# A change to a kernel

A Trainium2 kernel in Tile for eight cores. Each change is traced through the code before it is run; then its result is given, and at the end why.

## The inputs

From the reference program:

~~~python
kernel_name = 'mk_prb_d1_jaxref_r4_2cd30c'
def setup_float32(seed: int=0):
    np.random.seed(seed)
    _w = jnp.asarray
    def _L0_attn_setup():
        import jax, jax.numpy as jnp
        import numpy as np
        NUM_HEADS = 16
        HIDDEN = 256
        HEAD_DIM = HIDDEN // NUM_HEADS
        B, L = (1, 512)
        key = jax.random.key(0)
        ks = jax.random.split(key, 5)
        scale = 1.0 / np.sqrt(HIDDEN)
        x = jax.random.normal(ks[0], (B, L, HIDDEN), dtype=jnp.float32)
        Wq = jax.random.normal(ks[1], (HIDDEN, HIDDEN), dtype=jnp.float32) * scale
        Wk = jax.random.normal(ks[2], (HIDDEN, HIDDEN), dtype=jnp.float32) * scale
        Wv = jax.random.normal(ks[3], (HIDDEN, HIDDEN), dtype=jnp.float32) * scale
        Wo = jax.random.normal(ks[4], (HIDDEN, HIDDEN), dtype=jnp.float32) * scale
        return {'x': x, 'Wq': Wq, 'Wk': Wk, 'Wv': Wv, 'Wo': Wo}
    _L0_attn_in = _L0_attn_setup()
    def _L0_ffn_setup():
        import jax, jax.numpy as jnp
        import numpy as np
        B, S, H, I, E, TOP_K = (1, 512, 256, 512, 8, 2)
        key = jax.random.key(0)
        ks = jax.random.split(key, 6)
        x = jax.random.normal(ks[0], (B, S, H), dtype=jnp.float32)
        Wr = jax.random.normal(ks[1], (H, E), dtype=jnp.float32) * (1.0 / np.sqrt(H))
        br = jnp.zeros((E,), dtype=jnp.float32)
        W1 = jax.random.normal(ks[2], (E, H, I), dtype=jnp.float32) * (1.0 / np.sqrt(H))
        W3 = jax.random.normal(ks[3], (E, H, I), dtype=jnp.float32) * (1.0 / np.sqrt(H))
        W2 = jax.random.normal(ks[4], (E, I, H), dtype=jnp.float32) * (1.0 / np.sqrt(I))
        return {'x': x, 'Wr': Wr, 'br': br, 'W1': W1, 'W3': W3, 'W2': W2}
    _L0_ffn_in = _L0_ffn_setup()
    _d = {'L0_attn_x': _L0_attn_in['x'], 'L0_attn_Wq': _L0_attn_in['Wq'], 'L0_attn_Wk': _L0_attn_in['Wk'], 'L0_attn_Wv': _L0_attn_in['Wv'], 'L0_attn_Wo': _L0_attn_in['Wo'], 'L0_ffn_Wr': _L0_ffn_in['Wr'], 'L0_ffn_br': _L0_ffn_in['br'], 'L0_ffn_W1': _L0_ffn_in['W1'], 'L0_ffn_W3': _L0_ffn_in['W3'], 'L0_ffn_W2': _L0_ffn_in['W2']}
    _x0 = _d['L0_attn_x']
    _d['L0_attn_x'] = jax.random.normal(jax.random.fold_in(jax.random.key(0), 1), (8, 1024, 256), dtype=_x0.dtype)
    del _x0
    return _d
def setup_inputs():
    return {k: jnp.asarray(v).astype(jnp.bfloat16) for k, v in setup_float32(0).items()}
~~~

## The kernel

This version passes the check below. Parts that the changes do not touch are left out, as marked.

~~~python
from contextlib import ExitStack
from concourse import bass, mybir
from concourse.libnrt import (
    TRN2_NUM_CORES_PER_NODE,
    PhysicalAddress,
    get_dma_mask_from_physical,
    logical_to_physical_core_id,
)
from concourse.kernels.custom_comms.operand import DstId, remote_transfer
BF = mybir.dt.bfloat16
F32 = mybir.dt.float32
I32 = mybir.dt.int32
U32 = mybir.dt.uint32
ALU = mybir.AluOpType
ACT = mybir.ActivationFunctionType
AX = mybir.AxisListType
PSUM = bass.MemoryType.PSUM
P = 128
NT = 8
H = 256
# ... lines 21 to 29 stand in the diff
    return {"L0_attn_x": (("core_a", "core_b", "hbm"), None, None)}
def targets(node_id_4):
    phys_of = [logical_to_physical_core_id(lg, node_id_4, trn_type="TRN2") for lg in range(NODE)]
    out = {}
    for lg, ps in enumerate(phys_of):
        pd = phys_of[lg - lg % 8]
        out[ps] = (lg % 8, pd, get_dma_mask_from_physical(ps, pd))
    return out
def bc1(ap, n):
    return ap.unsqueeze(1).to_broadcast([ap.shape[0], n, ap.shape[1]])
def bc2(ap, n):
    return ap.unsqueeze(2).to_broadcast([ap.shape[0], ap.shape[1], n])
class Kernel:
    def __init__(self, tc, ins, out):
        self.tc, self.nc, self.ins, self.out = tc, tc.nc, ins, out
    def iota(self, name, dtype, pattern, base, mul=0):
        n = 1
        for _, k in pattern:
            n *= k
        t = self.cst.tile([P, n], dtype, name=name)
        self.nc.gpsimd.iota(t[:], pattern=pattern, base=base, channel_multiplier=mul,
                            allow_small_or_imprecise_dtypes=True)
        return t
    def load(self):
        nc, ins, big = self.nc, self.ins, self.big
# ... lines 55 to 67 left out
        self.w1, self.w3, self.w2 = [], [], []
        self.wa = big.tile([P, 5, 6, 512], BF, name="wa", tag="wa")
        self.wb = big.tile([P, 3, 6, 512], BF, name="wb")
        self.load_pair(0)
    def load_pair(self, pr, after=None):
        nc, tc, ins = self.nc, self.tc, self.ins
        for e in (2 * pr, 2 * pr + 1):
            w = self.wa[:, e] if e < 5 else self.wb[:, e - 5]
            a, b, c = w[:, 0:2], w[:, 2:4], w[:, 4:6].rearrange("p a (b h) -> p (a b) h", h=H)
            for t, n in ((a, "W1"), (b, "W3"), (c, "W2")):
                i = nc.sync.dma_start(out=t, in_=ins["L0_ffn_" + n][e].rearrange("(c p) i -> p c i", p=P))
                if after is not None:
                    tc.add_manual_dep(i.ins, after.ins.name, mybir.DependencyInfo(
                        mybir.DependencyClass.Sync, mybir.DependencyReason.DATA), reason="leave the DMA queues free")
            self.w1.append(a)
            self.w3.append(b)
            self.w2.append(c)
    def constants(self):
        nc, cst = self.nc, self.cst
        V, G = nc.vector, nc.gpsimd
        self.eps = cst.tile([P, 1], F32, name="eps")
        V.memset(self.eps[:], 1e-5)
        warm = cst.tile([P, 1], F32, name="warm")
        nc.scalar.activation(warm[:], self.eps[:], ACT.Sqrt)
        self.ident = cst.tile([P, P], BF, name="ident")
        V.memset(self.ident[:], 1.0)
        G.affine_select(out=self.ident[:], in_=self.ident[:], pattern=[[1, P]], compare_op=ALU.is_equal,
                        fill=0.0, base=0, channel_multiplier=-1)
        self.ones = cst.tile([P, P], BF, name="ones")
        V.memset(self.ones[:], 1.0)
        self.before = cst.tile([P, P], BF, name="before")
        V.memset(self.before[:], 1.0)
# ... lines 100 to 109 stand in the diff
        self.p1 = self.iota("p1", F32, [[0, 1]], 1, 1)
        self.mask = cst.tile([P, C], BF, name="mask")
        V.memset(self.mask[:], 1.0)
        for a in range(2):
            G.affine_select(out=self.mask[C * a:C * a + C, :], in_=self.mask[C * a:C * a + C, :], pattern=[[1, C]],
                            compare_op=ALU.is_ge, fill=0.0, base=0, channel_multiplier=-1)
        self.bd = cst.tile([P, 8, 17], BF, name="bd")
        V.memset(self.bd[:], 1.0)
        G.affine_select(out=self.bd[:], in_=self.bd[:], pattern=[[-16, 8], [0, 17]], compare_op=ALU.is_ge,
                        fill=0.0, base=0, channel_multiplier=1)
        G.affine_select(out=self.bd[:], in_=self.bd[:], pattern=[[16, 8], [0, 17]], compare_op=ALU.is_ge,
                        fill=0.0, base=15, channel_multiplier=-1)
        pi = cst.tile([P, 1], I32, name="pi")
        G.iota(pi[:], pattern=[[0, 1]], base=0, channel_multiplier=1)
        par = cst.tile([P, 1], I32, name="par")
        V.tensor_scalar(out=par[:], in0=pi[:], scalar1=16, scalar2=None, op0=ALU.bitwise_and)
        self.parity = cst.tile([P, 2], F32, name="parity")
        V.tensor_scalar(out=self.parity[:, 0:1], in0=par[:], scalar1=0.0, scalar2=None, op0=ALU.is_equal)
        V.tensor_scalar(out=self.parity[:, 1:2], in0=par[:], scalar1=0.0, scalar2=None, op0=ALU.not_equal)
    def bank(self, shape, dtype, name, tag="a"):
        return self.ps.tile(shape, dtype, name=name, tag=tag, bufs={"a": 3, "py": 2, "at": 2}[tag])
    def route(self):
        nc, big, sm = self.nc, self.big, self.sm
        V, x = nc.vector, self.x
        st = sm.tile([P, NT, 6], F32, name="st")
        mv = self.mv = sm.tile([P, NT, 2], F32, name="mv")
        xT = big.tile([P, 2, 2, 512], BF, name="xT", tag="xT_o")
# ... lines 137 to 144 left out
        for kc in range(2):
# ... lines 146 to 160 left out
        t0 = sm.tile([P, 8, 8], F32, name="t0")
        t1 = sm.tile([P, 8, 8], F32, name="t1")
        V.tensor_tensor(out=t0[:], in0=bc2(mv[:, :, 0], 8), in1=bc1(cs[:], 8), op=ALU.mult)
        V.tensor_tensor(out=t1[:], in0=bc2(sd[:], 8), in1=bc1(self.br[:], 8), op=ALU.mult)
        V.tensor_tensor(out=t0[:], in0=t0[:], in1=t1[:], op=ALU.subtract)
        L = sm.tile([P, 8, 8], F32, name="L")
        V.tensor_tensor(out=L[:], in0=lp[:, 0:8, :], in1=t0[:], op=ALU.subtract)
        rstd = self.rstd = sm.tile([P, NT], F32, name="rstd")
        V.reciprocal(rstd[:], sd[:])
        top = sm.tile([P, 8, 8], F32, name="top")
        idx = sm.tile([P, 8, 8], U32, name="idx")
        for j in range(NT):
            V.max(out=top[:, j, :], in_=L[:, j, :])
        for j in range(NT):
            V.max_index(out=idx[:, j, :], in_max=top[:, j, :], in_values=L[:, j, :])
# ... lines 176 to 199 stand in the diff
        ri = sm.tile([P, 16], I32, name="ri")
        rf = sm.tile([P, 16], F32, name="rf")
        V.tensor_scalar(out=bi[:], in0=si[:], scalar1=7, scalar2=None, op0=ALU.logical_shift_right)
        V.tensor_scalar(out=ri[:], in0=si[:], scalar1=127, scalar2=None, op0=ALU.bitwise_and)
        ohR = sm.tile([P, 16, P], BF, name="ohR")
        ohB = sm.tile([P, 16, NB], BF, name="ohB")
        V.tensor_tensor(out=ohB[:], in0=self.iota_b[:].rearrange("p (k b) -> p k b", b=NB), in1=bc2(bi[:], NB),
                        op=ALU.is_equal)
        rv = sm.tile([P, 3, 16, NB], BF, name="rv")
        V.tensor_scalar(out=rv[:, 0], in0=ohB[:], scalar1=self.p1[:], scalar2=None, op0=ALU.mult)
        V.tensor_tensor(out=rv[:, 1], in0=ohB[:], in1=self.ct[:].rearrange("p (k b) -> p k b", b=NB), op=ALU.mult)
        V.tensor_copy(rf[:], ri[:])
        for k in range(16):
            (nc.gpsimd if k >= 13 else V).tensor_scalar(out=ohR[:, k, :], in0=self.iota_r[:], scalar1=rf[:, k:k + 1],
                                                        scalar2=None, op0=ALU.is_equal)
        tab = self.bank([P, NB], F32, "tab", "py")
        for k in range(16):
            for i in range(2):
                nc.tensor.matmul(tab[:], lhsT=ohR[:, k, :], rhs=rv[:, i, k], start=k + i == 0, stop=k + i == 16)
        self.dsti = sm.tile([P, NB], I32, name="dsti")
        V.tensor_scalar(out=self.dsti[:], in0=tab[:], scalar1=-1.0, scalar2=None, op0=ALU.add)
# ... lines 221 to 233 stand in the diff
            V.tensor_sub(dm[:], top[:, :, 1], top[:, :, 0])
            V.tensor_tensor(out=dm[:], in0=dm[:], in1=rstd[:], op=ALU.mult)
            self.exps = [nc.scalar.activation(dm[:], dm[:], ACT.Exp)]
            V.tensor_scalar(out=w[:, 0, :], in0=dm[:], scalar1=1.0, scalar2=None, op0=ALU.add)
            V.reciprocal(w[:, 0, :], w[:, 0, :])
            V.tensor_tensor(out=w[:, 1, :], in0=dm[:], in1=w[:, 0, :], op=ALU.mult)
            V.tensor_tensor(out=rv[:, 2], in0=ohB[:], in1=bc2(w[:].rearrange("p c t -> p (c t)"), NB), op=ALU.mult)
            tab = self.bank([P, NB], F32, "tabw", "py")
            for k in range(16):
                nc.tensor.matmul(tab[:], lhsT=ohR[:, k, :], rhs=rv[:, 2, k], start=k == 0, stop=k == 15)
            self.gw = sm.tile([P, NB], F32, name="gw")
            nc.scalar.copy(self.gw[:], tab[:])
    def xnorm(self):
        nc, big, sm = self.nc, self.big, self.sm
# ... lines 248 to 263 left out
        self.load_pair(1)
    def weights(self, i):
        nc = self.nc
        t = self.bank([P, 2, 2, H], BF, "pw", "at")
        for u in range(2):
            for ic in range(2):
                for oc in range(2):
                    nc.tensor.transpose(t[:, u, ic, oc * P:(oc + 1) * P],
                                        self.wraw[i + u][:, oc, ic * P:(ic + 1) * P], self.ident[:])
        s = self.big.tile([P, 2, 2, H], BF, name=f"wT{i}")
        with self.tc.issue_after(self.rooted.ins):
            nc.scalar.copy(s[:], t[:])
        return [s[:, 0], s[:, 1]]
# ... lines 277 to 283 stand in the diff
                for kc in range(2):
                    for j in range(4):
                        nc.tensor.transpose(t[:, kc, :].rearrange("p (J c i q) -> p J c i q", J=2, c=2, i=2)[:, j // 2, :, j % 2],
                                            self.xn[:, 4 * n + j, kc * P:(kc + 1) * P], self.ident[:])
            nc.scalar.copy(xnT[:, :, 512 * n:512 * n + 512], t[:])
        self.qk = [big.tile([P, 2, 1024], BF, name=f"qk{i}") for i in range(2)]
        for n in range(2):
            for i in range(2):
                for mc in range(2):
                    t = self.bank([P, 512], F32, "pq", "at" if mc else "a")
                    with tc.issue_after(self.ranked.ins):
# ... lines 295 to 305 stand in the diff
                        if n == 0:
                            nc.vector.tensor_tensor(out=dst, in0=e[:], in1=r[:], op=ALU.add)
                        else:
                            nc.vector.scalar_tensor_tensor(out=dst, in0=t[:], scalar=1.0, in1=e[:], op0=ALU.add,
                                                           op1=ALU.max)
    @staticmethod
    def tile_of(ap, J, c):
        return ap[:, (2 * J + c) * P:(2 * J + c + 1) * P]
    @staticmethod
    def chunk(n):
        return n - n % 4 + n % 4 // 2 + 2 * (n % 2)
    def project_v(self):
        nc, big = self.nc, self.big
# ... lines 319 to 324 left out
        for J in range(4):
# ... lines 326 to 332 left out
        self.qm = big.tile([P, 2, 16, 2, C], BF, name="qm")
        self.kt = big.tile([P, NT, H], BF, name="kt", tag="xn_kt")
        for n in range(2):
# ... lines 336 to 341 left out
            for u in range(4):
                for mc in range(2):
                    nc.tensor.transpose(t[:, u, mc * P:(mc + 1) * P], self.tile_of(self.qk[1][:, mc], 2 * n + u // 2, u % 2),
                                        self.ident[:])
            nc.scalar.copy(self.kt[:, 4 * n:4 * n + 4, :], t[:])
    def gather(self, sb):
        nc = self.nc
        g = self.wk.tile([P, H], BF, name="xg", bufs=8)
        nc.gpsimd.indirect_dma_start(out=g[:], out_offset=None, in_=self.xn_d[:, :],
                                     in_offset=bass.IndirectOffsetOnAxis(ap=self.srci[:, sb:sb + 1], axis=0))
        return g
    def scatter(self, t, sb):
        nc, tc = self.nc, self.tc
        y = self.wk.tile([P, H], BF, name="y", bufs=6)
        nc.scalar.activation(y[:], t[:], ACT.Copy, scale=self.gw[:, sb:sb + 1])
        i = nc.gpsimd.indirect_dma_start(out=self.y_d[:, :], out_offset=bass.IndirectOffsetOnAxis(
            ap=self.dsti[:, sb:sb + 1], axis=0), in_=y[:], in_offset=None, bounds_check=2047, oob_is_err=False)
# ... lines 359 to 459 stand in the diff
            bf, rf, now = f[:, 224:240], f[:, 240:256], f[:, 256:257]
            V.tensor_copy(si, slot)
            V.tensor_scalar(out=bi, in0=si, scalar1=7, scalar2=None, op0=ALU.logical_shift_right)
            V.tensor_scalar(out=ri, in0=si, scalar1=127, scalar2=None, op0=ALU.bitwise_and)
            V.tensor_copy(bf, bi)
            V.tensor_copy(rf, ri)
            for k in range(16):
                V.tensor_scalar(out=self.ohR[:, k, :], in0=self.iota_r[:], scalar1=rf[:, k:k + 1], scalar2=None,
# ... lines 468 to 473 left out
            with tc.For_i(0, n, 1):
# ... lines 475 to 497 left out
                px = self.bank([P, 2, P], BF, "pxx", "py")
# ... lines 499 to 510 left out
                for ic in range(4):
                    nc.tensor.matmul(t[:], lhsT=hT[:, ic], rhs=w2[:, ic], start=ic == 0, stop=ic == 3)
                nc.scalar.activation(y, t[:], ACT.Copy, scale=gw)
                nc.gpsimd.indirect_dma_start(out=self.y_d[:, :], out_offset=bass.IndirectOffsetOnAxis(ap=dsti, axis=0),
                                             in_=y, in_offset=None, bounds_check=2047, oob_is_err=False)
    def states(self):
        nc, ps = self.nc, self.ps
        kv = ps.tile([P, 2, 8, 17], F32, name="kv", tag="kv", bufs=1)
        self.state = self.big.tile([P, 15, 2, 8, 17], BF, name="state")
        for n in range(15):
            J, i, c = n // 4, n // 2 % 2, n % 2
            for mc in range(2):
                nc.tensor.matmul(kv[:, mc], lhsT=self.kt[:, 2 * J + c, mc * P:(mc + 1) * P],
                                 rhs=self.v[:, J, c, 8 * mc:8 * mc + 8, i, :], start=n == 0 and mc == 0,
# ... lines 525 to 553 stand in the diff
            for i in range(2):
                for c in range(2):
                    n = 4 * J + 2 * i + c
                    if n:
                        nc.tensor.matmul(o[C * c:C * c + C, i], lhsT=q[:, mc, self.chunk(n) * C:(self.chunk(n) + 1) * C],
# ... lines 559 to 565 stand in the diff
            V.tensor_scalar(out=rec[:], in0=o[:, :, :, 16], scalar1=1e-6, scalar2=None, op0=ALU.max)
            V.reciprocal(rec[:], rec[:])
            V.tensor_tensor(out=an[:, :, 8 * mc:8 * mc + 8], in0=o[:, :, :, 0:16],
                            in1=rec[:].unsqueeze(3).to_broadcast([P, 2, 8, 16]), op=ALU.mult)
        for i in range(2):
            t = self.bank([P, 384], F32, "pt", "py" if late else "at")
            tT = t[:, 256:384].bitcast(BF).rearrange("p (c q) -> p c q", c=2)
            af = an[:, i].rearrange("p h d -> p (h d)")
            for kc in range(2):
                nc.tensor.transpose(tT[:, kc, :], af[:, kc * P:(kc + 1) * P], self.ident[:])
            aT = wk.tile([P, 2, P], BF, name="aT", bufs=3)
            nc.scalar.copy(aT[:], tT)
# ... lines 578 to 594 stand in the diff
        self.big = stack.enter_context(tc.tile_pool(name="big", bufs=1))
        self.sm = stack.enter_context(tc.tile_pool(name="sm", bufs=1))
        self.wk = stack.enter_context(tc.tile_pool(name="wk", bufs=3))
        self.ps = stack.enter_context(tc.tile_pool(name="ps", bufs=1, space=PSUM))
        with tc.block(schedule_with_timeline_sim=True):
            self.load()
            self.constants()
# ... lines 602 to 623 stand in the diff
                rank, pd, mask = table[arm.pa.phys]
                pa = PhysicalAddress.from_phys(pd)
# ... lines 626 to 644 stand in the diff
~~~

## The check

Each version is built for the chip and then run in the instruction-level simulator with its race detector on. The run must end, and the outputs must be finite and agree with the reference within bounds. A version can fail by a data race, a semaphore race, a deadlock, NaN or inf, wrong values, a read of memory that it has not written, or a refusal by the build. The simulator fills memory that was never written with NaN and refuses most reads of bytes that still belong to an earlier tile. Tile gives a tile its slot at its first write; tiles of one tag take their slots in the order in which the code first writes them, while other ready work may be reordered; a deadlock over slots is found when the kernel is built.

## Change 1, to the kernel above

~~~diff
--- before.py
+++ after.py
@@ -21,9 +21,10 @@
 NH = 16
 NE = 8
 CAP = 320
+EARLY = 192
+HALF = 4
 NB = 20
 C = 64
-PIECES = 4
 NODE = TRN2_NUM_CORES_PER_NODE
 ENGINES = 16
 def input_shard_spec():
@@ -100,10 +101,18 @@
         G.affine_select(out=self.before[:], in_=self.before[:], pattern=[[1, P]], compare_op=ALU.is_gt,
                         fill=0.0, base=0, channel_multiplier=-1)
         self.iota8 = self.iota("iota8", F32, [[1, 8]], 0)
-        self.base = cst.tile([1, 9, 8], BF, name="base")
-        G.iota(self.base[:], pattern=[[0, 9], [CAP, 8]], base=0, channel_multiplier=0,
-               allow_small_or_imprecise_dtypes=True)
-        G.memset(self.base[:, 8, :], 0.0)
+        self.sign = cst.tile([P, 8], F32, name="sign")
+        V.memset(self.sign[:], 1.0)
+        V.memset(self.sign[:].rearrange("p (k a) -> p k a", a=2)[:, :, 0], -1.0)
+        self.base = cst.tile([1, 10, 8], BF, name="base")
+        self.base1 = cst.tile([1, 10, 8], BF, name="base1")
+        b, b1 = (t[:].rearrange("p r (k a) -> p r k a", a=2) for t in (self.base, self.base1))
+        for a in range(2):
+            G.iota(b[:, :, :, a], pattern=[[0, 10], [(2 * a - 1) * 2 * CAP, 4]], base=(2 * a - 1) * CAP,
+                   channel_multiplier=0, allow_small_or_imprecise_dtypes=True)
+        V.memset(self.base[:, 8:10, :], 0.0)
+        V.memset(self.base1[:], 0.0)
+        V.memset(b1[:, 0:8, :, 0], 1.0)
         self.iota_r = self.iota("iota_r", BF, [[1, P]], 0)
         self.iota_b = self.iota("iota_b", F32, [[0, 16], [1, NB]], 0)
         self.ct = self.iota("ct", BF, [[P, 16], [0, NB]], 0)
@@ -176,24 +185,43 @@
         oh = sm.tile([P, 2, 8, 8], F32, name="oh")
         V.tensor_tensor(out=oh[:], in0=idx[:, :, 0:2].rearrange("p t c -> p c t").unsqueeze(3).to_broadcast([P, 2, 8, 8]),
                         in1=self.iota8[:].unsqueeze(1).unsqueeze(1).to_broadcast([P, 2, 8, 8]), op=ALU.is_equal)
-        M = sm.tile([P, 9, 8], BF, name="M")
-        V.memset(M[:, 8, :], 0.0)
+        M = sm.tile([P, 10, 8], BF, name="M")
+        V.memset(M[:, 8:10, :], 0.0)
         V.tensor_tensor(out=M[:, 0:8], in0=oh[:, 0], in1=oh[:, 1], op=ALU.add)
-        pos = self.bank([P, 9, 8], F32, "pos", "py")
-        nc.tensor.matmul(pos[:], lhsT=self.ones[0:1, :], rhs=self.base[:], start=True, stop=True)
+        pos = self.bank([P, 10, 8], F32, "pos", "py")
+        for t in (self.base, self.base1):
+            nc.tensor.matmul(pos[:], lhsT=self.ones[0:1, :], rhs=t[:], start=t is self.base, stop=True,
+                             skip_group_check=True)
         nc.tensor.matmul(pos[:], lhsT=self.before[:], rhs=M[:], start=False, stop=True, skip_group_check=True)
         for j in range(NT):
             self.ranked = nc.tensor.matmul(pos[:, j + 1:9, :], lhsT=self.ones[:], rhs=bc1(M[:, j, :], 8 - j),
                                            start=False, stop=True, skip_group_check=True)
-        lim = sm.tile([P, 2, 8], F32, name="lim")
-        V.tensor_scalar(out=lim[:], in0=idx[:, :, 0:2].rearrange("p t c -> p c t"), scalar1=float(CAP),
-                        scalar2=float(CAP), op0=ALU.mult, op1=ALU.add)
+        counted = self.bank([P, 8], F32, "half", "at")
+        with self.tc.issue_after(self.ranked.ins):
+            for j in range(HALF):
+                nc.tensor.matmul(counted[:], lhsT=self.ones[:], rhs=M[:, j, :], start=j == 0, stop=j == HALF - 1)
+        idx2 = idx[:, :, 0:2].rearrange("p t c -> p c t")
+        ohs = sm.tile([P, 2, 8, 8], F32, name="ohs")
+        V.tensor_tensor(out=ohs[:], in0=oh[:], in1=self.sign[:].unsqueeze(1).unsqueeze(1).to_broadcast([P, 2, 8, 8]),
+                        op=ALU.mult)
+        odd = sm.tile([P, 2, 8], U32, name="odd")
+        V.tensor_scalar(out=odd[:], in0=idx2, scalar1=1, scalar2=None, op0=ALU.bitwise_and)
+        sg = sm.tile([P, 16], F32, name="sgn")
+        V.tensor_scalar(out=sg[:], in0=odd[:].rearrange("p c t -> p (c t)"), scalar1=2.0, scalar2=-1.0, op0=ALU.mult,
+                        op1=ALU.add)
+        lim = sm.tile([P, 16], F32, name="lim")
+        V.scalar_tensor_tensor(out=lim[:].rearrange("p (c t) -> p c t", c=2), in0=idx2, scalar=float(CAP),
+                               in1=sg[:].rearrange("p (c t) -> p c t", c=2), op0=ALU.mult, op1=ALU.mult)
+        V.scalar_tensor_tensor(out=lim[:], in0=odd[:].rearrange("p c t -> p (c t)"), scalar=float(CAP - 1), in1=lim[:],
+                               op0=ALU.mult, op1=ALU.add)
         sel = sm.tile([P, 2, 8, 8], F32, name="sel")
-        V.tensor_tensor(out=sel[:], in0=pos[:, 0:8, :].unsqueeze(1).to_broadcast([P, 2, 8, 8]), in1=oh[:], op=ALU.mult)
-        slot = self.slot = sm.tile([P, 16], F32, name="slot")
+        V.tensor_tensor(out=sel[:], in0=pos[:, 0:8, :].unsqueeze(1).to_broadcast([P, 2, 8, 8]), in1=ohs[:], op=ALU.mult)
+        slot = sm.tile([P, 16], F32, name="slot")
         V.tensor_reduce(out=slot[:], in_=sel[:].rearrange("p c t e -> p (c t) e"), op=ALU.add, axis=AX.X)
+        dslot = sm.tile([P, 16], F32, name="dslot")
+        V.tensor_tensor(out=dslot[:], in0=slot[:], in1=sg[:], op=ALU.mult)
         over = sm.tile([P, 16], F32, name="over")
-        V.tensor_tensor(out=over[:], in0=slot[:], in1=lim[:].rearrange("p c t -> p (c t)"), op=ALU.is_ge)
+        V.tensor_tensor(out=over[:], in0=dslot[:], in1=lim[:], op=ALU.is_gt)
         si = sm.tile([P, 16], I32, name="si")
         V.scalar_tensor_tensor(out=si[:], in0=over[:], scalar=8192.0, in1=slot[:], op0=ALU.mult, op1=ALU.add)
         bi = sm.tile([P, 16], I32, name="bi")
@@ -221,13 +249,18 @@
         self.srci = sm.tile([P, NB], I32, name="srci")
         self.routed = V.tensor_scalar(out=self.srci[:], in0=self.dsti[:], scalar1=1023, scalar2=None, op0=ALU.bitwise_and)
         with self.tc.issue_after(self.routed.ins):
-            nbx = sm.tile([P, 8], I32, name="nbx")
-            V.tensor_scalar(out=nbx[:], in0=pos[:, 8, :], scalar1=float(127 - CAP), scalar2=0.0, op0=ALU.add, op1=ALU.max)
+            nbx = sm.tile([P, 2, 8], I32, name="nbx")
+            for i, (t, cap) in enumerate(((counted[:], EARLY), (pos[:, 8, :], CAP))):
+                V.tensor_scalar(out=nbx[:, i], in0=t, scalar1=float(127 - cap), scalar2=0.0, op0=ALU.add, op1=ALU.max)
             V.tensor_scalar(out=nbx[:], in0=nbx[:], scalar1=7, scalar2=None, op0=ALU.logical_shift_right)
-            self.extra = sm.tile([1, 1], I32, name="extra")
+            extra = sm.tile([1, 2], I32, name="extra")
             with nc.allow_low_precision(reason="small integers"):
-                V.tensor_reduce(out=self.extra[:], in_=nbx[0:1, :], op=ALU.add, axis=AX.X)
-        self.oh, self.lim, self.over, self.nbx, self.ohR = oh, lim, over, nbx, ohR
+                V.tensor_reduce(out=extra[:], in_=nbx[0:1], op=ALU.add, axis=AX.X)
+            rank = sm.tile([P, 16], F32, name="rank")
+            V.tensor_tensor(out=rank[:], in0=dslot[:], in1=lim[:], op=ALU.subtract)
+            V.tensor_scalar(out=rank[:], in0=rank[:], scalar1=float(CAP - 1), scalar2=None, op0=ALU.add)
+            self.extra = [nc.values_load(extra[0:1, i:i + 1], min_val=0, max_val=16) for i in range(2)]
+        self.oh, self.rank, self.nbx, self.ohR = oh, rank, nbx, ohR
         with self.tc.issue_after(self.routed.ins):
             w = self.w = sm.tile([P, 2, 8], F32, name="w")
             dm = sm.tile([P, 8], F32, name="dm")
@@ -277,7 +310,7 @@
     def project_qk(self):
         nc, big, wk, tc = self.nc, self.big, self.wk, self.tc
         wT = self.weights(0)
-        xnT = self.xnT = big.tile([P, 2, 1024], BF, name="xnT")
+        xnT = self.xnT = big.tile([P, 2, 1024], BF, name="xnT", tag="xnT")
         for n in range(2):
             t = self.bank([P, 2, 512], BF, "ptr")
             with tc.issue_after(self.ranked.ins):
@@ -295,11 +328,11 @@
                         for kc in range(2):
                             nc.tensor.matmul(t[:], lhsT=wT[i][:, kc, mc * P:(mc + 1) * P],
                                              rhs=xnT[:, kc, n * 512:(n + 1) * 512], start=kc == 0, stop=kc == 1)
-                    e = wk.tile([P, 512], BF, name="eq", bufs=5)
+                    e = wk.tile([P, 512], BF, name="eq", bufs=4)
                     self.exps.append(nc.scalar.activation(e[:], t[:], ACT.Exp))
                     dst = self.qk[i][:, mc, n * 512:(n + 1) * 512]
                     if n == 0:
-                        r = wk.tile([P, 512], BF, name="rq", bufs=4)
+                        r = wk.tile([P, 512], BF, name="rq", bufs=2)
                         nc.scalar.activation(r[:], t[:], ACT.Relu)
                     with tc.issue_after(self.routed.ins):
                         nc.vector.tensor_scalar(out=e[:], in0=e[:], scalar1=1.0, scalar2=None, op0=ALU.min)
@@ -359,101 +392,113 @@
         for o in self.scatters:
             tc.declare_no_dep(i.ins, o.ins, reason="disjoint rows")
         self.scatters.append(i)
-    def experts(self):
-        nc, ps, wk = self.nc, self.ps, self.wk
-        self.y_d = nc.dram_tensor("y_d", [2048, H], BF)
+    def silu(self, out, g):
+        with ExitStack() as st:
+            for i in self.exps:
+                st.enter_context(self.tc.issue_after(i.ins))
+            i = self.nc.scalar.activation(out, g, ACT.Silu)
+        if self.first_act is None:
+            self.first_act = i
+    def start_experts(self):
+        self.y_d = self.nc.dram_tensor("y_d", [2048, H], BF)
         self.scatters = []
+        self.gathered = {}
         self.first_act = None
-        def silu(out, g):
-            with ExitStack() as st:
-                for i in self.exps:
-                    st.enter_context(self.tc.issue_after(i.ins))
-                i = nc.scalar.activation(out, g, ACT.Silu)
-            if self.first_act is None:
-                self.first_act = i
-        for pr in range(4):
-            xT = wk.tile([P, 5, 2, P], BF, name="xgT", bufs=2)
-            for k in range(5):
-                xg = self.gather(5 * pr + k)
-                t = ps.tile([P, 2, P], BF, name="px", tag="py", bufs=2)
-                for kc in range(2):
-                    i = nc.tensor.transpose(t[:, kc, :], xg[:, kc * P:(kc + 1) * P], self.ident[:])
-                if pr == 0 and k == 1:
-                    self.first_pe = i
-                if k % 2 or pr == 0 and k < 4:
-                    i = nc.scalar.copy(xT[:, k], t[:])
-                    if pr == k == 0:
-                        self.load_pair(2, i)
-                        self.load_pair(3, i)
-                else:
-                    i = nc.vector.tensor_copy(xT[:, k], t[:])
-                    if pr == 0:
-                        self.first = i
-            hr = wk.tile([P, 4, P], BF, name="hr", bufs=2)
-            for u in range(2):
-                e = 2 * pr + u
-                w13 = (self.w1[e], self.w3[e])
-                k0 = 3 * u
-                hT = wk.tile([P, 4, 256], BF, name="hT", bufs=3)
-                for ic in range(4):
-                    t = self.bank([P, 2, 256], F32, "pg")
-                    for gu in range(2):
+    def tokens(self, blocks, first=False):
+        nc, wk = self.nc, self.wk
+        xT = wk.tile([P, 2, 384], BF, name="xgT", bufs=3)
+        for k, sb in enumerate(blocks):
+            xg = self.gathered.pop(sb) if sb in self.gathered else self.gather(sb)
+            t = self.bank([P, 2, P], BF, "px", "py")
+            for kc in range(2):
+                i = nc.tensor.transpose(t[:, kc, :], xg[:, kc * P:(kc + 1) * P], self.ident[:])
+            dst = xT[:, :, k * P:(k + 1) * P]
+            if k % 2 == 0:
+                j = nc.scalar.copy(dst, t[:])
+                if first and not k:
+                    self.load_pair(2, j)
+                    self.load_pair(3, j)
+            else:
+                j = nc.vector.tensor_copy(dst, t[:])
+                if first:
+                    self.first, self.first_pe = j, i
+        return xT
+    def down(self, parts, sb):
+        nc = self.nc
+        t = self.bank([P, H], F32, "py", "py")
+        n = P // len(parts)
+        for ic in range(4):
+            for u, (h, e) in enumerate(parts):
+                nc.tensor.matmul(t[n * u:n * u + n, :], lhsT=h[:, ic], rhs=self.w2[e][:, ic, :], start=ic == 0,
+                                 stop=ic == 3, skip_group_check=True)
+        self.scatter(t, sb)
+    def early(self, pr):
+        nc, wk = self.nc, self.wk
+        xT = self.tokens([5 * pr + k for k in (1, 2, 3)], pr == 0)
+        h = []
+        for u in range(2):
+            e = 2 * pr + u
+            hT = wk.tile([P, 4, EARLY], BF, name="hT", bufs=4)
+            for ic in range(4):
+                t = self.bank([P, 2, EARLY], F32, "pg")
+                for gu, w in enumerate((self.w1[e], self.w3[e])):
+                    for kc in range(2):
+                        nc.tensor.matmul(t[:, gu], lhsT=w[:, kc, ic * P:(ic + 1) * P],
+                                         rhs=xT[:, kc, EARLY * u:EARLY * (u + 1)], start=kc == 0, stop=kc == 1)
+                s = wk.tile([P, 256], BF, name="sg", bufs=4)
+                self.silu(s[:, 0:EARLY], t[:, 0])
+                nc.vector.tensor_tensor(out=hT[:, ic, :], in0=t[:, 1], in1=s[:, 0:EARLY], op=ALU.mult)
+            h.append(hT)
+            if not u:
+                self.down([(hT[:, :, 0:P], e)], 5 * pr + 1)
+        self.down([(h[0][:, :, P:EARLY], e - 1), (h[1][:, :, 0:64], e)], 5 * pr + 2)
+        self.down([(h[1][:, :, 64:EARLY], e)], 5 * pr + 3)
+    def late(self, pr):
+        nc, wk = self.nc, self.wk
+        xT = self.tokens([5 * pr, 5 * pr + 4])
+        for u in range(2):
+            e = 2 * pr + u
+            hT = wk.tile([P, 4, EARLY], BF, name="hT", bufs=4)
+            for ic in range(0, 4, 2):
+                t = self.bank([P, 2, 2, P], F32, "pg")
+                for gu, w in enumerate((self.w1[e], self.w3[e])):
+                    for i in range(2):
                         for kc in range(2):
-                            nc.tensor.matmul(t[:, gu].rearrange("p (k s) -> p k s", k=2),
-                                             lhsT=w13[gu][:, kc, ic * P:(ic + 1) * P],
-                                             rhs=xT[:, k0:k0 + 2, kc, :], start=kc == 0, stop=kc == 1)
-                    s = wk.tile([P, 256], BF, name="sg", bufs=4)
-                    silu(s[:], t[:, 0])
-                    nc.vector.tensor_tensor(out=hT[:, ic, :], in0=t[:, 1], in1=s[:], op=ALU.mult)
-                t = self.bank([P, 2, 4, 64], F32, "pgr")
-                for ic in range(4):
-                    for gu in range(2):
-                        for kc in range(2):
-                            nc.tensor.matmul(t[:, gu, ic], lhsT=w13[gu][:, kc, ic * P:(ic + 1) * P],
-                                             rhs=xT[:, 2, kc, 64 * u:64 * u + 64], start=kc == 0, stop=kc == 1)
-                s = wk.tile([P, 4, 64], BF, name="sgr", bufs=2)
-                silu(s[:], t[:, 0])
-                nc.vector.tensor_tensor(out=hr[:, :, 64 * u:64 * u + 64], in0=t[:, 1], in1=s[:], op=ALU.mult)
-                for k in range(2):
-                    t = ps.tile([P, H], F32, name="py", tag="py", bufs=2)
-                    for ic in range(4):
-                        nc.tensor.matmul(t[:], lhsT=hT[:, ic, k * P:(k + 1) * P], rhs=self.w2[e][:, ic, :],
-                                         start=ic == 0, stop=ic == 3)
-                    self.scatter(t, 5 * pr + k0 + k)
-            t = ps.tile([P, H], F32, name="py", tag="py", bufs=2)
-            for ic in range(4):
-                for u in range(2):
-                    nc.tensor.matmul(t[64 * u:64 * u + 64, :], lhsT=hr[:, ic, 64 * u:64 * u + 64],
-                                     rhs=self.w2[2 * pr + u][:, ic, :], start=ic == 0, stop=ic == 3,
-                                     skip_group_check=True)
-            self.scatter(t, 5 * pr + 2)
-    def overflow(self):
-        nc, tc, sm, wk, ps = self.nc, self.tc, self.sm, self.wk, self.ps
+                            nc.tensor.matmul(t[:, gu, i], lhsT=w[:, kc, (ic + i) * P:(ic + i + 1) * P],
+                                             rhs=xT[:, kc, P * u:P * (u + 1)], start=kc == 0, stop=kc == 1)
+                s = wk.tile([P, 256], BF, name="sg", bufs=4)
+                self.silu(s[:], t[:, 0].rearrange("p i s -> p (i s)"))
+                nc.vector.tensor_tensor(out=hT[:, ic:ic + 2, 0:P], in0=t[:, 1], in1=s[:].rearrange("p (i s) -> p i s", i=2),
+                                        op=ALU.mult)
+            self.down([(hT[:, :, 0:P], e)], 5 * pr + 4 * u)
+    def overflow(self, which, tiles, lowest):
+        nc, tc, big = self.nc, self.tc, self.big
         V = nc.vector
-        n = nc.values_load(self.extra[0:1, 0:1], min_val=0, max_val=16)
+        n = self.extra[which]
         with tc.If(n > 0):
-            scratch = self.big.tile([P, 3, 6, 512], BF, name="scratch", tag="wb")
-            w13 = scratch[:, 0, 0:4].rearrange("p (g c) i -> p g c i", g=2)
-            w2 = scratch[:, 0, 4:6].rearrange("p a (b h) -> p (a b) h", h=H)
-            g = scratch[:, 1, 0, 0:H]
-            xT = scratch[:, 1, 1, 0:H].rearrange("p (c s) -> p c s", c=2)
-            y = scratch[:, 1, 2, 0:H]
-            sg = scratch[:, 1, 3, 0:P]
-            hT = scratch[:, 1, 4].rearrange("p (c s) -> p c s", c=4)
-            f = scratch[:, 2].rearrange("p a b -> p (a b)").bitcast(F32)
+            w13 = big.tile([P, 2, 2, 512], BF, name=f"w13x{which}", tag="xn_kt")
+            rest = big.tile([P, 4, 512], BF, name=f"rest{which}", tag="xnT")
+            small = big.tile([P, 1152], BF, name=f"small{which}", tag="small")
+            w2 = rest[:, 0:2].rearrange("p a (b h) -> p (a b) h", h=H)
+            hT = rest[:, 2].rearrange("p (c s) -> p c s", c=4)
+            g = rest[:, 3, 0:H]
+            xT = rest[:, 3, H:2 * H].rearrange("p (c s) -> p c s", c=2)
+            y = small[:, 0:H]
+            sg = small[:, H:H + P]
+            f = small[:, H + P:1152].bitcast(F32)
             inc, off, sel = f[:, 0:8], f[:, 8:16], f[:, 16:144].rearrange("p (k e) -> p k e", e=8)
-            V.tensor_copy(inc, self.nbx[:])
+            V.tensor_copy(inc, self.nbx[:, which])
             for e in range(1, 8):
                 V.tensor_tensor(out=inc[:, e:e + 1], in0=inc[:, e:e + 1], in1=inc[:, e - 1:e], op=ALU.add)
-            V.tensor_tensor(out=off, in0=inc, in1=self.nbx[:], op=ALU.subtract)
-            V.tensor_scalar(out=off, in0=off, scalar1=128.0, scalar2=None, op0=ALU.mult)
-            V.scalar_tensor_tensor(out=off, in0=self.iota8[:], scalar=-float(CAP), in1=off, op0=ALU.mult, op1=ALU.add)
-            V.tensor_scalar(out=off, in0=off, scalar1=-float(CAP), scalar2=None, op0=ALU.add)
+            V.tensor_tensor(out=off, in0=inc, in1=self.nbx[:, which], op=ALU.subtract)
+            V.tensor_scalar(out=off, in0=off, scalar1=128.0, scalar2=-float(lowest), op0=ALU.mult, op1=ALU.add)
             V.tensor_tensor(out=sel, in0=self.oh[:].rearrange("p c t e -> p (c t) e"), in1=bc1(off, 16), op=ALU.mult)
             slot, nov = f[:, 144:160], f[:, 160:176]
             V.tensor_reduce(out=slot, in_=sel, op=ALU.add, axis=AX.X)
-            V.tensor_tensor(out=slot, in0=slot, in1=self.slot[:], op=ALU.add)
-            V.tensor_tensor(out=nov, in0=self.slot[:], in1=self.lim[:].rearrange("p c t -> p (c t)"), op=ALU.is_lt)
+            V.tensor_tensor(out=slot, in0=slot, in1=self.rank[:], op=ALU.add)
+            V.tensor_scalar(out=nov, in0=self.rank[:], scalar1=float(lowest), scalar2=None, op0=ALU.is_lt)
+            if tiles < NT:
+                V.memset(nov.rearrange("p (c t) -> p c t", c=2)[:, :, tiles:NT], 1.0)
             V.scalar_tensor_tensor(out=slot, in0=nov, scalar=16384.0, in1=slot, op0=ALU.mult, op1=ALU.add)
             fi = f.bitcast(I32)
             si, bi, ri = fi[:, 176:192], fi[:, 192:208], fi[:, 208:224]
@@ -525,29 +570,30 @@
                                  stop=True, skip_group_check=True)
             nc.vector.tensor_tensor(out=self.state[:, n], in0=kv[:],
                                     in1=self.bd[:].unsqueeze(1).to_broadcast([P, 2, 8, 17]), op=ALU.mult)
-    def scores(self):
+    def scores(self, J):
         nc, V = self.nc, self.nc.vector
         k = self.qk[1]
         mask = self.mask[:].unsqueeze(1).to_broadcast([P, 8, C])
-        self.ss = self.big.tile([P, 4, 2, 2, 2, 2, 2, C], BF, name="ss")
-        for J in range(4):
-            for rp in range(2):
-                sc = [self.bank([P, 2, 2, 2, C], F32, "sc", "at") for _ in range(2)]
-                for c in range(2):
-                    for mc in range(2):
-                        for i in range(2):
-                            for r in range(2):
-                                b = 32 * (2 * rp + r)
-                                n = self.chunk(4 * J + 2 * i + c)
-                                nc.tensor.matmul(sc[r][C * i:C * i + C, c, mc], lhsT=k[b:b + 32, mc, n * C:(n + 1) * C],
-                                                 rhs=self.qm[b:b + 32, mc, n], start=True, stop=True)
-                for r in range(2):
-                    dst = self.ss[:, J, rp, r].rearrange("p c m a q -> p (c m a) q")
-                    nc.scalar.copy(dst, sc[r][:].rearrange("p c m a q -> p (c m a) q"))
-                    V.tensor_tensor(out=dst, in0=dst, in1=mask, op=ALU.mult)
+        ss = self.wk.tile([P, 2, 2, 2, 2, 2, C], BF, name="ss", bufs=2)
+        for rp in range(2):
+            sc = [self.bank([P, 2, 2, 2, C], F32, "sc", "at") for _ in range(2)]
+            for c in range(2):
+                for mc in range(2):
+                    for i in range(2):
+                        for r in range(2):
+                            b = 32 * (2 * rp + r)
+                            n = self.chunk(4 * J + 2 * i + c)
+                            nc.tensor.matmul(sc[r][C * i:C * i + C, c, mc], lhsT=k[b:b + 32, mc, n * C:(n + 1) * C],
+                                             rhs=self.qm[b:b + 32, mc, n], start=True, stop=True)
+            for r in range(2):
+                dst = ss[:, rp, r].rearrange("p c m a q -> p (c m a) q")
+                nc.scalar.copy(dst, sc[r][:].rearrange("p c m a q -> p (c m a) q"))
+                V.tensor_tensor(out=dst, in0=dst, in1=mask, op=ALU.mult)
+        return ss
     def attend(self, J):
         nc, V, wk, q = self.nc, self.nc.vector, self.wk, self.qk[0]
-        late = J >= 2
+        ss = self.scores(J)
+        late = J >= 3
         an = wk.tile([P, 2, NH, 16], BF, name="an", bufs=2)
         for mc in range(2):
             o = self.bank([P, 2, 8, 17], F32, "pa", "a" if late else "at")
@@ -559,7 +605,7 @@
                                          rhs=self.state[:, n - 1, mc], start=i == 0 or n == 2, stop=True, skip_group_check=True)
             for h in range(8):
                 for c in range(2):
-                    nc.tensor.matmul(o[C * c:C * c + C, :, h, :], lhsT=self.ss[:, J, h // 4, h // 2 % 2, c, mc, h % 2],
+                    nc.tensor.matmul(o[C * c:C * c + C, :, h, :], lhsT=ss[:, h // 4, h // 2 % 2, c, mc, h % 2],
                                      rhs=self.v[:, J, c, 8 * mc + h], start=False, stop=True,
                                      skip_group_check=True)
             rec = wk.tile([P, 2, 8], F32, name="rec", bufs=3)
@@ -578,17 +624,18 @@
             for kc in range(2):
                 nc.tensor.matmul(t[:, 0:256], lhsT=aT[:, kc, :], rhs=self.wo[:, kc, :], start=kc == 0, stop=kc == 1)
             V.tensor_tensor(out=self.b[:, 2 * J + i, :], in0=t[:, 0:256], in1=self.x[:, 2 * J + i, :], op=ALU.add)
-    def combine(self):
+    def combine(self, a, b, n):
         nc, wk = self.nc, self.wk
         yv = self.y_d[:, :].rearrange("(c t p) h -> p c t h", c=2, p=P)
-        self.o = self.big.tile([P, NT, H], BF, name="o", tag="xT_o")
-        for j in range(0, NT, 2):
-            yy = wk.tile([P, 2, 2, H], BF, name="yy", bufs=4)
+        loads = []
+        for j in range(a, b, n):
+            yy = wk.tile([P, 2, 2, H], BF, name="yy", bufs=2)
             for c in range(2):
-                nc.sync.dma_start(out=yy[:, c], in_=yv[:, c, j:j + 2, :])
+                loads.append((nc.scalar if c and b == NT else nc.sync).dma_start(out=yy[:, c, 0:n], in_=yv[:, c, j:j + n, :]))
             s = wk.tile([P, 2, H], BF, name="ys", bufs=2)
-            nc.vector.tensor_tensor(out=s[:], in0=yy[:, 0], in1=yy[:, 1], op=ALU.add)
-            nc.vector.tensor_tensor(out=self.o[:, j:j + 2, :], in0=self.b[:, j:j + 2, :], in1=s[:], op=ALU.add)
+            nc.vector.tensor_tensor(out=s[:, 0:n], in0=yy[:, 0, 0:n], in1=yy[:, 1, 0:n], op=ALU.add)
+            nc.vector.tensor_tensor(out=self.o[:, j:j + n, :], in0=self.b[:, j:j + n, :], in1=s[:, 0:n], op=ALU.add)
+        return loads
     def compute(self, stack):
         tc = self.tc
         self.cst = stack.enter_context(tc.tile_pool(name="cst", bufs=1))
@@ -602,22 +649,50 @@
             self.route()
             self.xnorm()
             self.project_qk()
-            self.experts()
+            self.start_experts()
+            self.early(0)
+            def filler():
+                st = ExitStack()
+                for i in (self.first, self.first_pe, self.first_act):
+                    st.enter_context(tc.issue_after(i.ins))
+                return st
             self.b = self.big.tile([P, NT, H], F32, name="b")
-            with tc.issue_after(self.first.ins), tc.issue_after(self.first_pe.ins), tc.issue_after(self.first_act.ins):
+            self.o = self.big.tile([P, NT, H], BF, name="o", tag="xT_o")
+            self.early(1)
+            with filler():
                 self.project_v()
                 self.states()
-                self.scores()
-                for J in range(4):
-                    self.attend(J)
-            self.overflow()
-            self.combine()
-    def send(self):
+            self.early(2)
+            with filler():
+                self.attend(0)
+            self.early(3)
+            with filler():
+                self.attend(1)
+            self.late(0)
+            self.overflow(0, HALF, EARLY)
+            self.combine(0, HALF, 2)
+            self.late(1)
+            with filler():
+                self.attend(2)
+            for pr in (2, 3):
+                for k in (0, 4):
+                    self.gathered[5 * pr + k] = self.gather(5 * pr + k)
+        if self.out is not None:
+            self.send(0, HALF, HALF)
+        with tc.block(schedule_with_timeline_sim=True):
+            self.exps = []
+            self.late(2)
+            self.late(3)
+            self.overflow(1, NT, CAP)
+            self.attend(3)
+            self.combine(HALF, NT, 2)
+        if self.out is not None:
+            self.send(HALF, NT, 2)
+    def send(self, a, b, K):
         nc, tc, out = self.nc, self.tc, self.out
-        K = NT // PIECES
-        recv = self.big.tile([P, PIECES, 7, K * H], BF, name="recv", tag="wa")
-        ov = out[:, :, :].rearrange("r (i t p) h -> p i r t h", i=PIECES, p=P)
-        with tc.collective(replica_groups=[list(range(8))], shared_outs=[recv[:]], sems=PIECES) as cc:
+        recv = self.big.tile([P, (b - a) // K, 7, K * H], BF, name=f"recv{a}", tag="wa" if a else "recv")
+        ov = out[:, :, :].rearrange("r (t p) h -> p t r h", p=P)
+        with tc.collective(replica_groups=[list(range(8))], shared_outs=[recv[:]], sems=(b - a) // K) as cc:
             same = targets(0) == targets(1)
             for arm in tc.SwitchCoreId([mybir.EngineType.Pool, mybir.EngineType.SP], n=NODE if same else 4 * NODE):
                 table = targets(arm.node_id_4 & 1)
@@ -626,19 +701,19 @@
                 n = sum(bin(t[2]).count("1") for t in table.values() if t[1] == pd and t[0])
                 if not rank:
                     cc.wait_entry_barrier(synchronizes=[])
-                for i in range(PIECES):
-                    mine = self.o[:, K * i:K * i + K, :]
+                for i in range(0, b - a, K):
+                    sem = cc.sems[i // K]
+                    mine = self.o[:, a + i:a + i + K, :]
                     if rank:
                         cc.remote_dma_fused([remote_transfer(
-                            dst_ids=[DstId(rid=pa.rid, pnc=pa.pnc)], dma_engine_mask=mask, remote_sem=cc.sems[i].sem,
-                            src=mine.rearrange("p t h -> p (t h)"), dst=recv[:, i, rank - 1])])
+                            dst_ids=[DstId(rid=pa.rid, pnc=pa.pnc)], dma_engine_mask=mask, remote_sem=sem.sem,
+                            src=mine.rearrange("p t h -> p (t h)"), dst=recv[:, i // K, rank - 1])])
                     else:
-                        nc.sync.dma_start(out=ov[:, i, 0], in_=mine)
-                        cc.wait_inc(cc.sems[i], n, acquire=[recv[:, i]])
-                        for r in range(1, 8):
-                            nc.sync.dma_start(out=ov[:, i, r], in_=recv[:, i, r - 1].rearrange("p (t h) -> p t h", h=H))
+                        nc.sync.dma_start(out=ov[:, a + i:a + i + K, 0], in_=mine)
+                        cc.wait_inc(sem, n, acquire=[recv[:, i // K]])
+                        for t in range(K):
+                            nc.sync.dma_start(out=ov[:, a + i + t, 1:8], in_=recv[:, i // K, :, t * H:(t + 1) * H])
 def kernel(tc, ins, outs):
     with ExitStack() as stack:
         k = Kernel(tc, ins, outs[0])
         k.compute(stack)
-        k.send()
~~~

### Trace

1. Hunks in order.
- Constants: `EARLY`, `HALF` in, `PIECES` out.
- `constants()`: `sign`, a ten-row `base`, `base1`.
- `route()`: ten-row `M` and `pos`, `counted` in tag "at", signed slots, `lim`, `dslot`, `rank`, two-wide `extra` loaded to values early.
- `project_qk`: tag "xnT", fewer `eq` and `rq` buffers.
- Experts: split into `tokens`, `early`, `late`, `down`.
- `overflow`: called twice, scratch in tags "xn_kt", "xnT", "small".
- `scores` per J, `ss` in `wk`.
- `combine` by range; `compute` in two blocks; `send` called twice, `recv` in "recv" and "wa".

2. Do the signed bases give whole slots? For a=0, `base` is -320-640k; for a=1 it is 320+640k. The magnitudes 320, 960, 1600 and 2240 are 5, 15, 25 and 35 times 64, exact in bf16. `base1` adds 1 to even experts, separately because 319 would not be exact. With sign -1, an even expert gives 320(e+1)-1-count: expert 0 starts at 319 and descends. Odd expert 1 gives 320+count. Rows 8 and 9 are cleared by V after the iota, on the same tile, so Tile orders them.

3. Does `pos` accumulate properly? The shape is 10x8 fp32, 320 bytes, one bank. Only the `base` matmul has start. j=0 writes rows 1:9 with 8 copies, j=7 writes row 8 with one. Row 8 becomes the total count. Per the Trainium skill's PSUM page, a matmul without the first flag adds where the bit is set, and the first matmul set every column used here.

4. Is the limit right on both sides? Even: `lim` = -320e, and -slot > -320e means slot below the range. Odd: `lim` = 320e+319, and slot above it is over. `rank` = dslot-lim+319: even expert 0, slot 319 gives -319-0+319 = 0; odd expert 1, slot 320 gives 320-639+319 = 0. An overflowing even slot can reach about -705; adding 8192 puts its block near 58, outside 0..19. The constants agree.

5. `counted` sums `M[:, 0..3]` with a start at j=0 and a stop at 3. Its V read has one PSUM input and an int32 SBUF output. `nbx[0:1]` is [1,2,8], reduced to `extra` [1,2], under the low-precision permission. Could its "at" slot lock up? Its reader needs `routed`, which depends on `pos` and the table matmuls, not on later "at" tiles. A second "at" slot also exists. No cycle shows.

6. Do early and late cover each slot once? A pair has 640 slots. Blocks 1,2,3 are slots 128..511: 192 of the even expert and 192 of the odd. `xT` columns 0:192 and 192:384 match. Block 1 takes h0 0:128; block 2 takes h0 128:192 to partitions 0..63 and h1 0:64 to 64..127; block 3 takes h1 64:192. Late takes blocks 0 and 4 through `5 * pr + 4 * u`. The late bank is 2x2x128x4 = 2048 bytes, exactly one bank, and each two-matmul group closes before the next starts.

7. Is every row of `combine(0, 4, 2)` written? First-half tokens hold the lowest ranks. Ranks below 192 come from the four `early` calls; the rest from `overflow(0, HALF, EARLY)`, whose slot is rank-192+128*prefix. Tiles 4..7 get `nov` 1.0 and move 16384 away. `late` later rewrites some first-half rows: are these ordered against the combine reads? `declare_no_dep` names only entries of `self.scatters`; the overflow DMA and combine loads are not in it, so Tile's edges stay. Among listed scatters the rows are disjoint.

8. The scratch tags: `xn_kt` holds 4096 bytes for `kt` and 4096 for `w13x0`. `kt` is last read in `states()`, issued before `overflow(0)`. `xnT` is 4096 against `rest` 4096, its visible readers earlier too. `attend(2)` and `attend(3)` read `qk`, `qm`, `state`, `v`, `ss`, none of these. `f` shrinks to 384 floats; printed uses end at 257. Lines 468 to 510 are partly left out and could use more; nothing printed says so.

9. Space: `recv0` adds 14336 bytes and `small` 2304. `ss` saves 8192, `hr` 2048, `sgr` 1024, `eq` and `rq` 3072, `yy` 4096, `xgT` 512: 18944 saved against about 17.6 KB added with small tiles. The total does not grow.

10. Prefetched gathers: four `xg` tiles live across the block boundary with eight slots, popped in the order 10, 14, 15, 19. `self.exps = []` removes issue edges to the first block. `b` rows 0..3 come from `attend(0)` and `attend(1)`, both before the first combine; rows 4..7 from J=2,3 before the second.

11. `send(0, 4, 4)`: one semaphore, recv [P,1,7,1024]. `send(4, 8, 2)`: two semaphores, [P,2,7,512], 14336 bytes within the 30720 of "wa". `mine` and `dst` match at K*H. Each piece waits `n`, the sum of mask bits of its senders, with `acquire` on its slice before the output DMAs. Can a sender hit "wa" while rank 0 still reads weights? `shared_outs=[recv[:]]` puts the tile under the collective's entry protocol, and the first `recv` has its own slot. Each output row range is stored once. How the builder reuses semaphores between two collectives is not printed.

12. `values_load` now runs twice early, and the second value crosses a SwitchCoreId. Both values are bounded: two experts at 1024 tokens give 12 blocks, below 16.

13. No fault follows from the printed lines. The riskiest new access is the combine read of `y_d` between scatters that may rewrite the same rows; the exclusion limited to `self.scatters` keeps its order. Residual doubt lies in left-out overflow lines and the paired collectives. The forecast is a pass.

Verdict before the run: it passes the check (chance of passing: 71 in 100).

### Result

The version failed with a semaphore race.

~~~text
concourse.bass_interp.WorkerRaceCondition: Worker process crashed during simulation: 1 (exit code 1), 2 (exit code 1), 3 (exit code 1), 4 (exit code 1), 6 (exit code 1), 7 (exit code 1)
Worker 1 raised bass_rust.SemaphoreRace: Pool (I-6577) waits for semaphore $255 monotonic_255 >= 16, which can be met by core 0 (I-1902) (incremented it to 2), core 1 (I-1902) (incremented it to 4), core 3 (I-1902) (incremented it to 6), core 2 (I-1902) (incremented it to 8), core 5 (I-1902) (incremented it to 10), core 6 (I-1902) (incremented it to 12), core 7 (I-1902) (incremented it to 14), core 4 (I-1902) (incremented it to 16) and also by core 6 (I-1902) (incremented it to 12), core 7 (I-1902) (incremented it to 14), core 4 (I-1902) (incremented it to 16), core 5 (I-3255) (incremented it  [cut]
(The other workers' errors are in this exception's `raised`, and on stderr.)
~~~

## Trying a fix

Worker 1's Pool wait I-6577 for `$255 monotonic_255 >= 16` is met by I-1902 of all eight cores, adding 2 each, and also by a set that includes core 5's I-3255; the message is cut there. I-1902 is likely the ready signal of `send(0, HALF, HALF)` and I-3255 that of `send(HALF, NT, 2)`, the call the change adds. Data flows only from ranks 1 to 7 into rank 0. Core 5 may pass its own first wait and signal again while core 0 has not passed its wait: nothing orders I-3255 after that wait or after the counted increments at core 0. While both rounds' signals count on one semaphore, a repair must make every second ready signal follow all first waits. Rank 0 already gathers a transfer from each peer, so it can acknowledge from the acquired `recv`; listing that buffer again in the second `shared_outs` holds the second signals. No third send follows, so one acknowledgement suffices.

~~~diff
--- before.py
+++ after.py
@@ -692,6 +692,8 @@
         nc, tc, out = self.nc, self.tc, self.out
         recv = self.big.tile([P, (b - a) // K, 7, K * H], BF, name=f"recv{a}", tag="wa" if a else "recv")
+        self.recvs = [recv] + (self.recvs if a else [])
         ov = out[:, :, :].rearrange("r (t p) h -> p t r h", p=P)
-        with tc.collective(replica_groups=[list(range(8))], shared_outs=[recv[:]], sems=(b - a) // K) as cc:
+        with tc.collective(replica_groups=[list(range(8))], shared_outs=[t[:] for t in self.recvs],
+                           sems=(b - a) // K) as cc:
             same = targets(0) == targets(1)
             for arm in tc.SwitchCoreId([mybir.EngineType.Pool, mybir.EngineType.SP], n=NODE if same else 4 * NODE):
@@ -709,7 +711,18 @@
                             dst_ids=[DstId(rid=pa.rid, pnc=pa.pnc)], dma_engine_mask=mask, remote_sem=sem.sem,
                             src=mine.rearrange("p t h -> p (t h)"), dst=recv[:, i // K, rank - 1])])
+                        if not a:
+                            back = get_dma_mask_from_physical(pd, arm.pa.phys)
+                            cc.wait_inc(sem, bin(back).count("1"), acquire=[recv[:, i // K]])
                     else:
                         nc.sync.dma_start(out=ov[:, a + i:a + i + K, 0], in_=mine)
                         cc.wait_inc(sem, n, acquire=[recv[:, i // K]])
+                        if not a:
+                            for peer, row in table.items():
+                                if row[1] == pd and row[0]:
+                                    to = PhysicalAddress.from_phys(peer)
+                                    cc.remote_dma_fused([remote_transfer(
+                                        dst_ids=[DstId(rid=to.rid, pnc=to.pnc)],
+                                        dma_engine_mask=get_dma_mask_from_physical(pd, peer), remote_sem=sem.sem,
+                                        src=recv[:, i // K, 0, 0:H], dst=recv[:, i // K, 0, 0:H])])
                         for t in range(K):
                             nc.sync.dma_start(out=ov[:, a + i + t, 1:8], in_=recv[:, i // K, :, t * H:(t + 1) * H])
~~~

Each peer's transfer follows its first wait, rank 0's acknowledgement reads `recv` only after all `n` increments, and each second ready signal waits for the first `recv`. That orders I-3255 after I-6577 on every core, with no extra bytes. The risks are that the ready signal may not honour a pending acquire on a repeated `shared_outs` buffer, that rank 0 has not sent before in this kernel, and that later sections may hide another fault. A pass is somewhat more likely than not. Chance of passing: 58 in 100.

The patched version passed the check.

The pass confirms that an acknowledgement from rank 0, tied to the next round through `recv`, puts the second signals behind the first waits. It does not test the three edits singly, and the patched version was not run on a chip. The "must" above is stricter than the rule: second signals ordered after the increments that each first wait counted would also do. "No extra bytes" holds for SBUF space only: each acknowledgement moves 512 bytes per partition. The patch cures the fault with real order. It gives up overlap: second ready signals now wait for rank 0's answer, and rank 0's own also for the reads of its first `recv`.

## Why change 1 failed

The rule is that no wait for a count may be open to different sets of increments. Another core's increment that a `>=` wait did not count is safe only when it is ordered after the wait, or after the increments that the wait counted. A peer that has passed its own wait knows that all signals reached itself, and nothing about another core's copies.

The earlier kernel opened one collective, so there was one round of signals and nothing later that could stand in for it. On a chip no harm is shown by the printed code or the message, and only the checker objects.

The trace in hindsight. Step 11 went wrong. It asked whether a sender could hit "wa" early and closed with "puts the tile under the collective's entry protocol". It never asked which semaphore that protocol counts on when it runs twice, and set the matter aside as "How the builder reuses semaphores between two collectives is not printed." The printed code raised the question: two calls reach one `tc.collective(...)` line with no argument telling the rounds apart, and nothing answers the senders after their data arrives. The patched version adds that answer.

In the patch, too, `cc.wait_inc` by default executes nothing; this core's later accesses to the buffer in `acquire=` wait. With the first `recv` in the second `shared_outs`, the second ready signal is held.

Step 13 left "the paired collectives" as residual doubt and ranked the `y_d` read above them. Its "No fault follows from the printed lines" claimed more than step 11 had settled. The sums in steps 6 and 9 hold: 18944 bytes saved and one 2048-byte bank for `late`.

To carry over. When a kernel opens a second collective over the same group, check whether both rounds' entry signals count on one semaphore, and whether anything keeps a core's second signal behind every peer's first wait, or behind the increments which that wait counted.
